# A change to a kernel

A Trainium2 kernel in raw Bass for eight cores. Each change is traced through the code before it is run; then its result is given, and at the end why.

## The inputs

From the reference program:

~~~python
kernel_name = 'mk_vit_tower_cls_d1_tok_img4096_r4_7762e8'
~~~

The reference program's inputs, by name, type and shape, before any split over the cores:

~~~text
x: float32 [32, 128, 64, 2]
cls_tok: float32 [1, 1, 1024]
L0_tok_log_dt: float32 [128, 2]
L0_tok_Lambda: float32 [64, 2]
L0_attn_wq: float32 [1024, 1024]
L0_attn_wk: float32 [256, 1024]
L0_attn_wv: float32 [256, 1024]
L0_attn_wo: float32 [1024, 1024]
L0_ffn_bases: int8 [4, 1024, 1024]
L0_ffn_alphas: float32 [4, 1024, 1]
~~~

## The kernel

This version passes the check below. Parts that the changes do not touch are left out, as marked.

~~~python
import math
from contextlib import ExitStack
import numpy as np
import concourse.bass as bass
from concourse import mybir
F32 = mybir.dt.float32
F32R = mybir.dt.float32r
BF16 = mybir.dt.bfloat16
ALU = mybir.AluOpType
ACT = mybir.ActivationFunctionType
AX = mybir.AxisListType
P = 128
NCORES = 8
BATCH = 32
NB = BATCH // NCORES
T = 128
H = T
D = 1024
NS = 64
IC = D // P
HD = 32
GROUPS = 4
KVW = 256
ROWS = NB * T
NA, NC, ND = 16, 8, 8
NBT = NC * ND
EPS_TOK = 1e-7
EPS_LN = 1e-5
TWO_PI = 2.0 * math.pi
MAGIC = 1.5 * 2.0**23
TURN = 6.283185
FAR = 1.0e30
ROOT_SCALE = HD ** -0.25
K = 4
OB = P // K
NPARTS = 3
PW = 256
RING = 4
PANELS = 14
V_PANEL, K_PANEL, Q_PANEL, O_PANEL, F_PANEL = 0, 1, 2, 6, 10
HC = 8
STEPS = H // HC
XK = 3
QUARTER = STEPS // 4
CW = 32
def host_constants(core):
# ... lines 47 to 50 left out
    exps = np.tile(e.astype(np.float32), (P, 1))
# ... lines 52 to 58 left out
    c["delta"] = np.tile(np.eye(OB, dtype=np.float32), (K, 1))
# ... lines 60 to 64 left out
    cos, sin = ROOT_SCALE * np.cos(emb).T, ROOT_SCALE * np.sin(emb).T
    sin = np.concatenate([-sin[: HD // 2], sin[HD // 2:]])
    c["rope"] = np.concatenate([np.tile(cos, (4, 1)), np.tile(sin, (4, 1))], axis=1).astype(np.float32)
    return c
def need(engine, semaphore, value):
    if value > 0:
        engine.wait_ge(semaphore, value)
def quarter_columns(t, blocks, quarter):
    return t[:, blocks, :].rearrange("p i (b q h) -> p i b q h", b=NB, q=4)[:, :, :, quarter, :]
def load_rows(sp, mem, io, steps, dst, loaded):
    for k in range(XK):
        sp.wait_ge(mem["tok_stored"][k], 16 * len(range(k, steps.stop, XK)))
    first, count = steps.start % QUARTER * HC * NB, len(steps) * HC * NB
    src = io["x_tok"][steps.start * HC:steps.stop * HC].rearrange("h b n -> (h b) n")
    sp.dma_start(dst[first:first + count, :], src).then_inc(loaded, 16)
def prelude(nc, mem, io, block, scope):
    CHUNKS = D // P
    PER = P // OB
    NBASE = 4
    DEEP = 3
    LATE = 6
    START = (0, 2 * QUARTER - 1, 3 * QUARTER - 1)
    SQUARE, NORM, RSTD = 1, 2, 5
    TURN_AFTER = (8, 11, STEPS - 1)
    HIGH_AFTER = (8, 12, STEPS - 1)
    LOW_AFTER = 11
    after = lambda i, lag: [t for t, first in enumerate(START) if min(first + lag, STEPS - 1) == i]
    before = lambda i, lag: [t for t, first in enumerate(START) if min(first + lag, STEPS) == i]
    PANEL_AFTER = (0, 1)
    SPLIT_AFTER = (9, 5)
    SECOND_LOW_AFTER = 9
    CHUNK_AFTER = {2: LATE, 5: LATE + 1}
    STORE_AFTER = {1: 2, 6: 3}
    ROWS_AFTER = {4: 0, 9: 1, 12: 2}
    A_QUARTERS = {1: 1, 4: 2, 7: 3}
    with ExitStack() as ctx:
        sb = lambda n, s, d=F32: ctx.enter_context(nc.sbuf_tensor(n, s, d))
        sem = lambda n: scope.enter_context(nc.semaphore(n))
        NE = ND + NC + NA
        NSMALL = 2 + NE + 11
# ... lines 105 to 114 left out
        SZ = {"D": H * ND, "C": H * NC, "A": H * NA}
        OFF = {"D": 0, "C": H * ND, "A": H * (ND + NC)}
# ... lines 117 to 131 left out
        inv = early(1, 11 * H, H)
        w1, w2 = early(1, 12 * H, H * NB), early(0, 0, H * NB)
        ut = early(0, H * NB, H * NB)
        m = sb("m", [P, 2, 2, H])
        cr = sb("cr", [P, 2, H])
        cp = sb("cp", [P, 2, H])
        U2 = sb("U2", [P, H * NB])
        work = sb("work", [P, 4 * DEEP, HC * NBT])
        B1, B2, G, G2 = ([work[:, DEEP * k + i, :] for i in range(DEEP)] for k in range(4))
        whole = work[:].rearrange("p k n -> p (k n)")
        PAIRS = HC // 2
        xk = [(mem["last_tokens"] if i == (STEPS - 1) % XK else sb(f"xk{i}", [P, PAIRS * NBT]))[:, 0:PAIRS * NBT]
              for i in range(XK)]
        NBLK = D // OB
# ... lines 146 to 161 left out
        pW = [ctx.enter_context(nc.psum_tensor(f"pW{i}", [P, IC, P], F32)) for i in range(2)]
# ... lines 163 to 165 left out
        pD = ctx.enter_context(nc.psum_tensor("pD", [P, H * ND], F32))
        pU = ctx.enter_context(nc.psum_tensor("pU", [P, 512], F32))
        pG = ctx.enter_context(nc.psum_tensor("pG", [P, 512], F32))
# ... lines 169 to 227 left out
        def tile_parts(t, half):
            i = slice(4 * half, 4 * half + 4)
            if t == 0:
                return mem["ch"][:, i, :], mem["cl"][:, i, :], pX[half][:, 0:4 * CW].rearrange("p (i c) -> p i c", i=4)
            return (quarter_columns(mem["th"], i, t - 1), quarter_columns(mem["tl"], i, t - 1),
                    pX[half].rearrange("p (i h b) -> p i b h", i=4, b=NB))
        tile_rows = lambda t: slice(0, CW) if t == 0 else slice(0, P)
        grid = lambda v, ne: v.rearrange("p (h e) -> p h e", e=ne)
        E0 = {"D": 0, "C": ND, "A": ND + NC}
        NEXP = {"D": ND, "C": NC, "A": NA}
# ... lines 238 to 240 left out
        A_CUTS = 4
        a_cut = lambda t, k: t[:, SZ["A"] // A_CUTS * k:SZ["A"] // A_CUTS * (k + 1)]
        def outer(v, n):
            e0, ne = E0[n], NEXP[n]
            return (v.unsqueeze(2).broadcast_to([P, H, ne]),
                    eshift[:, e0:e0 + ne].unsqueeze(1).broadcast_to([P, H, ne]))
        cut = lambda t, i, n: grid(t[:, i * HC * n:(i + 1) * HC * n], n)
        def b_product(C, Dd, i):
            return (cut(C, i, NC).unsqueeze(3).broadcast_to([P, HC, NC, ND]),
                    cut(Dd, i, ND).unsqueeze(2).broadcast_to([P, HC, NC, ND]))
        def g_product(U, A, i):
            return (cut(U, i, NB).unsqueeze(3).broadcast_to([P, HC, NB, NA]),
                    cut(A, i, NA).unsqueeze(2).broadcast_to([P, HC, NB, NA]))
        b_view = lambda t: t.rearrange("p (h c d) -> p h c d", h=HC, c=NC)
        g_view = lambda t: t.rearrange("p (h c a) -> p h c a", h=HC, c=NB)
        @block.sync
        def _(sp):
# ... lines 258 to 264 left out
            def store_weights(p):
                sp.wait_ge(wf_copied, 2 * p + 2)
                sp.dma_start(io["wf"][p], wfs[p % 2][:]).then_inc(wf_stored[p % 2], 16)
            store_weights(0)
            store_weights(1)
            for name in ("ident", "mask", "rope"):
                sp.dma_start(mem[name][:], io[name]).then_inc(mem["const_loaded"], 16)
            sp.dma_start(mem["xc"][:], io["cls"].partition_broadcast(P)).then_inc(mem["xc_loaded"], 16)
            def load_quarter(q):
                steps = range(QUARTER * q, QUARTER * (q + 1))
                if q < 2:
                    sp.wait_ge(wf_stored[q % 2], 32)
                    load_rows(sp, mem, io, steps, rows[q + 1], rows_loaded[q])
                else:
                    sp.wait_ge(turned, 2)
                    load_rows(sp, mem, io, steps if q == 2 else steps[:-1], mem["xn"][q - 2], mem["rows_loaded"][q - 2])
# ... lines 281 to 293 left out
        def _(pool):
            G_ = nc.gpsimd
            def load_bases(c):
                need(pool, wf_ready, c - NBASE + 1)
                pool.dma_start(base[c % NBASE][:], io["bases"][:, PER * c:PER * (c + 1)]).then_inc(
                    base_loaded[c % NBASE], 16)
# ... lines 300 to 304 left out
            def make_pick(chunks):
                cols = slice(NPARTS * PER * chunks.start, NPARTS * PER * chunks.stop)
                shape = [P, cols.stop - cols.start, OB]
                G_.tensor_tensor(pick[:, cols], deltab[:].unsqueeze(1).broadcast_to(shape),
                                 v[:, cols].unsqueeze(2).broadcast_to(shape), ALU.mult).then_inc(pick_ready, 1)
            pool.wait_ge(parts_ready, 1)
            make_pick(range(0, 2))
# ... lines 312 to 326 left out
            def scale_a2(quarter):
                v = a_cut(A2, quarter)
                G_.tensor_tensor(v, v, a_cut(mpart("A"), quarter), ALU.mult).then_inc(a2_scaled, 1)
# ... lines 330 to 333 left out
            def norm_parts(i):
                for t in before(i, RSTD):
                    r = tile_rows(t)
                    pool.wait_ge(var_ready, t + 1)
                    G_.tensor_tensor(rstd[r], var[r], mem["minus_half"][r], ALU.pow).then_inc(rstd_ready, 1)
# ... lines 339 to 361 left out
            def magnitudes(name):
                for e in range(NEXP[name]):
                    last = nc.scalar.activation(grid(mpart(name), NEXP[name])[:, :, e], a[:, 0, :], ACT.Exp,
                                                scale=eshift[:, E0[name] + e:E0[name] + e + 1])
                last.then_inc(mag_ready, 1)
            def copy_weights(n):
                p = n // 2
                act.wait_ge(wf_ready, n + 1)
                if n % 2 == 0:
                    need(act, wf_stored[p % 2], 16 * (p // 2))
                nc.scalar.activation(wfs[p % 2][:, :, P * (n % 2):P * (n % 2) + P], pW[min(n, LATE) % 2 if n < LATE else 1][:],
                                     ACT.Copy).then_inc(wf_copied, 1)
# ... lines 374 to 404 left out
            def high_parts(t):
                for half in range(2):
                    act.wait_ge(turned, 2 * t + half + 1)
                    high, _, source = tile_parts(t, half)
                    nc.scalar.activation(high, source, ACT.Copy).then_inc(high_ready, 1)
# ... lines 410 to 455 left out
        def _(dve):
            n = [0]
            def link(ins):
                n[0] += 1
                ins.then_inc(chain, 1)
                dve.wait_ge(chain, n[0])
            V = nc.vector
            dve.wait_ge(loaded, 32)
            V.tensor_tensor(lam2[:, 0:1], lam[:, 0:1], lam[:, 0:1], ALU.mult)
            link(V.tensor_tensor(lam2[:, 1:2], lam[:, 1:2], lam[:, 1:2], ALU.mult))
            V.tensor_tensor(lam2[:, 0:1], lam2[:, 0:1], lam2[:, 1:2], ALU.add)
            dve.wait_ge(dt_ready, 1)
            link(V.tensor_scalar(g[:, 0:1], lam[:, 0:1], 0.0, None, ALU.is_gt))
            for i in range(2):
                V.tensor_scalar(a[:, i, :], dt[:, i, :], lam[:, i:i + 1], None, ALU.mult)
            link(V.tensor_scalar(g[:, 4:5], g[:, 0:1], -2.0, 1.0, ALU.mult, ALU.add))
            link(V.tensor_scalar(z[:, 0], a[:], g[:, 4:5], None, ALU.mult))
            V.tensor_scalar(z[:, 1], z[:, 0], float(D), None, ALU.mult).then_inc(z_ready, 1)
# ... lines 474 to 476 left out
            for k, name in enumerate("DCA"):
                e = slice(E0[name], E0[name] + NEXP[name])
                last = V.tensor_scalar(eshift[:, e], exps[:, e], g[:, k + 1:k + 2], None, ALU.add)
            last.then_inc(a_ready, 1)
            dve.wait_ge(alpha_loaded, 32)
# ... lines 482 to 493 left out
            link(V.tensor_tensor(grid(pD[:], ND), *outer(turns_p, "D"), ALU.mult))
            link(V.tensor_scalar(k_d, pD[:], MAGIC, MAGIC, ALU.add, ALU.subtract))
            V.tensor_tensor(D2, pD[:], k_d, ALU.subtract).then_inc(d_phase, 1)
            dve.wait_ge(z_ready, 1)
            yv = pU[:].rearrange("p (s r h) -> p s r h", s=2, r=2)
            V.tensor_scalar(yv[:, 0], z[:, :, 1, :], 1.0 / TWO_PI, None, ALU.mult)
            link(V.tensor_scalar(yv[:, 1], z[:, :, 1, :], 0.5 / TWO_PI, None, ALU.mult))
            link(V.tensor_scalar(k_y, pU[:], MAGIC, MAGIC, ALU.add, ALU.subtract))
            V.tensor_tensor(phase_y[:], pU[:], k_y, ALU.subtract).then_inc(y_phase, 1)
            dve.wait_ge(a_phase, 1)
            V.tensor_scalar(whole[:, 0:SZ["A"]], A2, MAGIC, MAGIC, ALU.add, ALU.subtract).then_inc(a_round, 1)
            f_c = part("C")
            link(V.tensor_tensor(grid(f_c, NC), *outer(turns_p, "C"), ALU.mult))
            halves = [f_c[:, 512 * k:512 * k + 512] for k in range(2)]
            V.tensor_scalar(pU[:], halves[0], MAGIC, MAGIC, ALU.add, ALU.subtract)
            link(V.tensor_scalar(pG[:], halves[1], MAGIC, MAGIC, ALU.add, ALU.subtract))
            V.tensor_tensor(halves[0], halves[0], pU[:], ALU.subtract)
            link(V.tensor_tensor(halves[1], halves[1], pG[:], ALU.subtract))
# ... lines 512 to 516 left out
            dve.wait_ge(tanh2_ready, 2)
            V.tensor_scalar(ps, tanh, 1.0, None, ALU.add)
            link(V.tensor_scalar(qs, tanh, -1.0, 1.0, ALU.mult, ALU.add))
            dve.wait_ge(half2_ready, 1)
            link(V.tensor_tensor(ws, half2, ps, ALU.mult))
# ... lines 522 to 527 left out
            V.scalar_tensor_tensor(vs[:, 0], m[:, 0, 1], lam[:, 0:1], xs[:, 0], ALU.mult, ALU.subtract)
            V.scalar_tensor_tensor(vs[:, 1], m[:, 0, 1], lam[:, 1:2], xs[:, 1], ALU.mult, ALU.add)
            u_den = ps[:, 1]
            link(V.tensor_scalar(u_den, tanh2, -1.0, 1.0, ALU.mult, ALU.add))
            link(V.tensor_tensor(u_den, half2[:, 1], u_den, ALU.mult))
            link(V.tensor_tensor(u_den, u_den, tanh2, ALU.add))
            link(V.scalar_tensor_tensor(den, u_den, lam2[:, 0:1], root2, ALU.mult, ALU.add))
            link(V.tensor_tensor(ps[:, 0], den, qs[:, 0], ALU.mult))
            link(V.reciprocal(inv, ps[:, 0]))
            V.tensor_tensor(qs[:, 1], inv, qs[:, 1], ALU.mult)
            V.tensor_tensor(xs, m[:, :, 0], vs[:, 0:1].broadcast_to([P, 2, H]), ALU.mult)
            link(V.tensor_tensor(cr[:], m[:, :, 0], vs[:, 1:2].broadcast_to([P, 2, H]), ALU.mult))
            V.tensor_tensor(cp[:, 0], xs[:, 0], cr[:, 1], ALU.add)
            link(V.tensor_tensor(cp[:, 1], xs[:, 1], cr[:, 0], ALU.subtract))
            F = ws
            link(V.tensor_tensor(F, cp[:], qs[:, 1:2].broadcast_to([P, 2, H]), ALU.mult))
            per_image = lambda t: t.unsqueeze(2).broadcast_to([P, H, NB])
            wv = lambda t: grid(t, NB)
            dve.wait_ge(w_loaded, 48)
            V.scalar_tensor_tensor(wv(pU[:]), per_image(F[:, 1]), signs[:, 8:9], wv(w1), ALU.mult, ALU.mult)
# ... lines 548 to 558 left out
            def scale_a1(quarter):
                v = a_cut(A1[:], quarter)
                V.tensor_tensor(v, v, a_cut(mpart("A"), quarter), ALU.mult).then_inc(a1_scaled, 1)
            dve.wait_ge(a_sin, 1)
            scale_a1(0)
            def low_parts(t):
                for half in range(2):
                    dve.wait_ge(high_ready, 2 * t + half + 1)
                    high, low, source = tile_parts(t, half)
                    V.tensor_tensor(low, source, high.bitcast(F32), ALU.subtract).then_inc(low_ready, 1)
            for i in range(STEPS):
# ... lines 570 to 586 left out
                dve.wait_ge(g2_ready, i + 1)
                V.tensor_tensor(G[u], pG[:], G2[u], ALU.add).then_inc(g_ready, 1)
            low_parts(1)
            mem["low_of_last_rows"] = lambda: low_parts(2)
        @block.tensor
        def _(pe):
            def weights(n):
                pe.wait_ge(pick_ready, 1 if n < 2 else 2)
                pe.wait_ge(base_loaded[n % NBASE], 16 * (n // NBASE + 1))
                need(pe, wf_copied, n - 1 if n < LATE else n)
                for b in range(PER):
                    for i in range(IC):
                        for k in range(NPARTS):
                            last = nc.tensor.matmul(pW[n % 2 if n < LATE else 1][:, i, OB * b:OB * (b + 1)],
                                                    base[n % NBASE][:, b, P * i:P * (i + 1)],
                                                    pick[:, NPARTS * (PER * n + b) + k, :],
                                                    start=(k == 0), stop=(k == NPARTS - 1))
                last.then_inc(wf_ready, 1)
# ... lines 605 to 607 left out
            for i in range(STEPS):
# ... lines 609 to 613 left out
                for q in range(PAIRS):
                    for k, b in enumerate((B1, B2)):
                        for r in range(2):
                            h = 2 * q + r
                            last = nc.tensor.matmul(pK[i % 2][64 * r:64 * r + NB * NA, q * NBT:(q + 1) * NBT],
                                                    G[u][:, h * NB * NA:(h + 1) * NB * NA],
                                                    b[u][:, h * NBT:(h + 1) * NBT], start=(k == 0), stop=(k == 1))
                last.then_inc(multiplied, 1)
# ... lines 622 to 638 left out
UNIT = [(0, 0), (1, 0), (2, 0), (0, 1), (1, 1), (2, 1), (3, 0), (3, 1)]
UNITS = len(UNIT)
FIRST_UNITS = 3
KEY_PARTS = (slice(0, 2), slice(2, 4))
CLS = NB
VECTOR_SPLITS = range(F_PANEL - 1)
STATS = {"ns": "n", "ms": "m"}
ITEMS = ("x", "cv", "cvt", "ck", "ckt", "v", "k", "q", "o", "oc", "y", "f", "fc")
def schedule():
# ... lines 648 to 670 left out
    for u in range(UNITS + 1):
        for j in range(4):
            quarter = 4 * u + j - 1
            exponentials = [("ex", quarter // 4, quarter % 4)] if 0 <= quarter < 4 * UNITS else []
            if u < FIRST_UNITS or (u == FIRST_UNITS and j == 0):
                exponentials = [("ex", u, k) for k in first_exponentials[u, j]]
            turns = [("t", u - 1, j)] if u >= 1 else []
# ... lines 678 to 681 left out
            else:
                if u < UNITS:
                    s += {0: [("sc", u, 0), ("sc", u, 1)], 1: [], 2: [("sc", u, 3)], 3: []}[j]
                s += exponentials + turns if j == 0 else turns + (exponentials if j < 3 else [])
            if u >= 2 and j == 0:
                s += [("pv", u - 2)]
            if u >= 2 and j == 1:
                s += [("am", u - 2)]
            if u >= 1 and j == 1:
                s += [("on", u - 1), ("rb", u - 1)]
            if FIRST_UNITS <= u < UNITS and j == 1:
                s += [("sc", u, 2)]
            if u >= 2 and j == 1 + late:
                s += [("al", u - 2)]
            if u >= 2 and j == 2 + late:
                s += [("tl", u - 2)]
            if u >= 1 and j == 3:
                s += [("a", u - 1), ("ac", u - 1)]
            if j == 3:
                s += exponentials
            s += fill.get((u, j), [])
    last = UNITS - 1
    s += [("pv", last), ("m", 2)] + o(3, 0, 1) + [("am", last), ("al", last)] + o(3, 0, 2) + [("tl", last)]
    s += y(2)[:1] + o(3, 0, 3) + y(2)[1:]
    s += o(3, 1, 0) + [("split", 11), ("low", 11)] + o(3, 1, 1) + o(3, 1, 2) + o(3, 1, 3) + [("ms", 3)]
    s += [("f", 0, 0), ("m", 3), ("split", 12), ("f", 0, 1), ("low", 12), ("f", 0, 2), ("y", 3, 0), ("split", 13), ("f", 1, 0), ("y", 3, 1)]
    s += [("f", 1, 1), ("low", 13), ("fc",), ("f", 0, 3), ("f", 1, 2), ("f", 1, 3)]
    s += [("f", p, b) for p in range(2, 4) for b in range(NB)]
    return s
def banks_of(seq):
    attention = range(seq.index(("v", 0)), len(seq) - [step[0] for step in seq][::-1].index("pv"))
    bank, before, latest, turn = {}, {}, {}, 0
    for i, step in enumerate(seq):
        if step[0] in ITEMS:
            if step[0] == "k":
                bank[step], before[step] = 4 + step[1], None
                continue
            turn = (turn + 1) % (2 if i in attention else 4)
            bank[step], before[step] = turn, latest.get(turn)
            latest[turn] = step
    return bank, before
def place_of(panel):
    if panel < RING or panel == F_PANEL:
        return min(panel, RING)
    place = panel % RING if panel < F_PANEL else (panel - 1) % RING
    return {0: 1, 1: 0}.get(place, place)
def panel_of(step):
    kind = step[0]
    first = {"cv": V_PANEL, "v": V_PANEL, "ck": K_PANEL, "k": K_PANEL, "q": Q_PANEL, "o": O_PANEL, "f": F_PANEL, "fc": F_PANEL}
    if kind not in first:
        return None
    return first[kind] + (step[1] // 2 if kind == "q" else step[1] if kind in ("o", "f") else 0)
def transformer(nc, mem, io, block):
    SEQ = schedule()
    ITEM = {}
    for step in SEQ:
        if step[0] in ITEMS:
            ITEM[step] = len(ITEM)
    LAST_USE = {}
    for step, number in ITEM.items():
        if panel_of(step) is not None:
            LAST_USE[panel_of(step)] = number
    BANK, BEFORE = banks_of(SEQ)
    NORMS = {step: i for i, step in enumerate(s for s in SEQ if s[0] in ("n", "m"))}
    ROPES = {step: i for i, step in enumerate(s for s in SEQ if s[0] in ("k", "q"))}
    HIGHS = {step: i for i, step in enumerate(s for s in SEQ if s[0] in ("x", "al", "y"))}
    with ExitStack() as ctx:
        sb = lambda n, s, d=F32: ctx.enter_context(nc.sbuf_tensor(n, s, d))
        sem = lambda n: ctx.enter_context(nc.semaphore(n))
        stage, panel_loaded = mem["stage"], mem["panel_loaded"]
        wh = [mem[f"w{i}"][:, 0] for i in range(2)] + [sb(f"wh{i}", [P, IC, PW], F32R)[:] for i in range(2, RING)]
        wl = [mem[f"w{i}"][:, 1] for i in range(2)] + [sb(f"wl{i}", [P, IC, PW], F32R)[:] for i in range(2, RING)]
        ident, mask = mem["ident"], mem["mask"]
        rope = mem["rope"][:].rearrange("p (k t) -> p k t", k=2)
        x = sb("x", [P, NB, D])
        xc = mem["xc"]
        th, tl = mem["th"], mem["tl"]
        ctop = sb("ctop", [P, 2, CW])
        ch, cl = mem["ch"], mem["cl"]
        wsum = [sb(f"wsum{i}", [P, 2, PW]) for i in range(2)]
        xn = mem["xn"]
        stats = [sb(f"stats{i}", [P, 2, 6]) for i in range(2)]
        mv = [sb(f"mv{i}", [P, 2]) for i in range(2)]
        rstd = [sb(f"rstd{i}", [P, 1]) for i in range(2)]
        minus_half = mem["minus_half"]
        with ExitStack() as early:
            QT = early.enter_context(nc.sbuf_tensor("QT", [P, IC, ROWS], F32))
        after_queries = sb("after_queries", [P, 2, IC, PW], F32R)
        wh.append(after_queries[:, 0])
        wl.append(after_queries[:, 1])
        KT = sb("KT", [P, 2, ROWS])
        V = sb("V", [P, NB, KVW // HD, HD])
        rs = [sb(f"rs{i}", [P, ROWS]) for i in range(2)]
        TZ = T + 1
        pr = [sb(f"pr{i}", [P, 16 * TZ]) for i in range(2)]
        pt = [sb(f"pt{j}", [P, 4 * T]) for j in range(4)]
        ob = sb("ob", [P, 4 * T])
        top = [sb(f"top{i}", [P, 16]) for i in range(2)]
        sums = [sb(f"sums{i}", [P, 16]) for i in range(2)]
        ecls = [sb(f"ecls{i}", [P, 16]) for i in range(2)]
        rec = [sb(f"rec{i}", [P, 16]) for i in range(2)]
        kcls = sb("kcls", [P, 2])
        vcol = sb("vcol", [P, 2])
        vrow, krow = mem["last_tokens"][:, 0:KVW], mem["last_tokens"][:, KVW:2 * KVW]
        recb = mem["last_tokens"][:, 0:4 * T]
        pI = [ctx.enter_context(nc.psum_tensor(f"pI{i}", [P, ROWS], F32)) for i in range(2)]
        pS = [ctx.enter_context(nc.psum_tensor(f"pS{j}", [P, 4 * T], F32)) for j in range(4)]
        pT = ctx.enter_context(nc.psum_tensor("pT", [P, 4 * T], F32))
        pO = ctx.enter_context(nc.psum_tensor("pO", [P, 4 * T], F32))
        pR = pO
        item_banks = pI + pS
# ... lines 793 to 798 left out
        item_ready = sem("item_ready")
        item_taken = sem("item_taken")
        high_ready = sem("high_ready")
        cls_value = sem("cls_value")
# ... lines 803 to 805 left out
        key_ready = sem("key_ready")
        sin_done = sem("sin_done")
        roped = sem("roped")
        scored = sem("scored")
        masked = sem("masked")
# ... lines 811 to 823 left out
        stored = sem("stored")
        rotated = lambda step: (QT if step[0] == "q" else KT)[:, step[1], :]
        tile_cols = lambda b: slice(T * b, T * (b + 1))
        panel_cols = lambda p: slice(PW * p, PW * (p + 1))
        four = lambda bank: bank[:].rearrange("p (i t) -> p i t", i=4)
        def parts_of(step):
            kind = step[0]
            if kind == "al":
                b, kb = UNIT[step[1]]
                return [t[:, 4 * kb:4 * kb + 4, tile_cols(b)] for t in (th, tl)]
            blocks = slice(4 * step[2], 4 * step[2] + 4)
            if step[1] == CLS and kind == "y":
                return [t[:, blocks, :] for t in (ch, cl)]
            if kind == "x":
                return [quarter_columns(t, blocks, step[1]) for t in (th, tl)]
            return [t[:, blocks, tile_cols(step[1])] for t in (th, tl)]
        def source_of(step):
            if step[0] == "al":
                return four(ob)
            bank = item_banks[BANK[step]]
            if step[0] == "y" and step[1] == CLS:
                return bank[:, 0:4 * CW].rearrange("p (i t) -> p i t", i=4)
            if step[0] == "x":
                return bank[:].rearrange("p (i h b) -> p i b h", i=4, b=NB)
            return four(bank)
        with_zero = lambda t, j: t[:, 4 * TZ * j:4 * TZ * (j + 1)].rearrange("p (m k) -> p m k", m=4)
# ... lines 850 to 852 left out
        def _(sp):
            load_rows(sp, mem, io, range(STEPS - 1, STEPS), xn[1], mem["rows_loaded"][1])
            for n in range(2, PANELS):
# ... lines 856 to 859 left out
                if n == K_PANEL + 3:
                    for b in range(NB):
                        sp.dma_start(x[:, b, :], io["x_tok"][:, b, :]).then_inc(x_loaded, 16)
            stores = 0
            for step in SEQ:
                if step[0] == "f":
                    sp.wait_ge(item_taken, ITEM[step] + 1)
                    _, p, b = step
                    sp.dma_start(io["out"][b, :, panel_cols(p)], x[:, b, panel_cols(p)]).then_inc(stored, 16)
                    stores += 1
                elif step[0] == "fc":
                    sp.wait_ge(item_taken, ITEM[step] + 1)
                    sp.dma_start(io["out_cls"], xc[0:CW, 0:P]).then_inc(stored, 16)
                    stores += 1
            sp.wait_ge(stored, 16 * stores)
        def norm_rows(kind, tile):
            return slice(0, CW) if (kind, tile) == ("m", CLS) else slice(0, P)
        @block.gpsimd
        def _(pool):
# ... lines 879 to 882 left out
            for t in pr:
                nc.gpsimd.memset(t[:].rearrange("p (n k) -> p n k", k=TZ)[:, :, T:TZ], 0.0).then_inc(zeros_ready, 1)
            for step in SEQ:
                kind = step[0]
                if kind in STATS:
                    i = NORMS[STATS[kind], step[1]]
                    rows = norm_rows(STATS[kind], step[1])
                    pool.wait_ge(var_ready, i + 1)
                    nc.gpsimd.tensor_tensor(rstd[i % 2][rows, :], mv[i % 2][rows, 1:2], minus_half[rows, :],
                                            ALU.pow).then_inc(rstd_ready, 1)
                if kind == "low" and step[1] not in VECTOR_SPLITS:
                    n = step[1]
                    pool.wait_ge(split_high, n + 1)
                    if n - 1 in VECTOR_SPLITS:
                        pool.wait_ge(split_low, n)
                    for k in range(4):
                        c = slice(IC * PW // 4 * k, IC * PW // 4 * (k + 1))
                        last = nc.gpsimd.tensor_tensor(wl[place_of(n)].rearrange("p i n -> p (i n)")[:, c], stage[n % 2][:, c],
                                                       wh[place_of(n)].rearrange("p i n -> p (i n)")[:, c].bitcast(F32),
                                                       ALU.subtract)
                    last.then_inc(split_low, 1)
                elif kind == "sums":
                    n = step[1]
                    pool.wait_ge(panel_loaded[n % 2], 16 * (n // 2 + 1))
                    if n - O_PANEL >= 2:
                        pool.wait_ge(item_ready, ITEM["oc", n - O_PANEL - 2] + 1)
                    out = wsum[n % 2][:]
                    of_head = stage[n % 2][:].rearrange("p (k m n) -> p k m n", k=2, m=GROUPS)
                    for m in range(1, GROUPS):
                        done = sum_ready if m == GROUPS - 1 else sum_chain
                        if m > 1:
                            pool.wait_ge(sum_chain, (GROUPS - 2) * (n - O_PANEL) + m - 1)
                        nc.gpsimd.tensor_tensor(out, of_head[:, :, 0] if m == 1 else out, of_head[:, :, m],
                                                ALU.add).then_inc(done, 1)
                elif kind == "rb":
                    u = step[1]
                    pool.wait_ge(on_done, u + 1)
                    if u >= 1:
                        pool.wait_ge(spread_turned, u)
                    else:
                        pool.wait_ge(item_taken, ITEM["v", NB - 1] + 1)
                        pool.wait_ge(item_ready, ITEM["ckt",] + 1)
                    nc.gpsimd.tensor_copy(recb.rearrange("p (m j d) -> p m j d", m=4, j=4),
                                          rec[u % 2][:].rearrange("p (j m) -> p m j", m=4).unsqueeze(3)
                                          .broadcast_to([P, 4, 4, HD])).then_inc(spread, 1)
                elif kind in ("k", "q"):
                    r = ROPES[step]
                    if kind == "q":
                        pool.wait_ge(item_taken, ITEM[step] + 1)
                    else:
                        pool.wait_ge(key_ready, step[1] + 1)
                    both = lambda ap: ap.rearrange("p (b t) -> p b t", t=T)
                    sin = rope[:, 1:2, :].broadcast_to([P, NB, T])
                    nc.gpsimd.tensor_tensor(both(rs[r % 2][:]), both(rs[r % 2][:]), sin, ALU.mult).then_inc(sin_done, 1)
                    pool.wait_ge(sin_done, r + 1)
                    out = rotated(step)
                    nc.gpsimd.tensor_tensor(out, out, rs[r % 2][:],
                                            ALU.add if kind == "q" else ALU.subtract).then_inc(roped, 1)
        @block.scalar
        def _(act):
            for step in SEQ:
                kind = step[0]
                if kind == "split":
                    n = step[1]
                    act.wait_ge(panel_loaded[n % 2], 16 * (n // 2 + 1))
                    earlier = [k for k in range(n) if place_of(k) == place_of(n)]
                    if earlier:
                        act.wait_ge(item_ready, LAST_USE[earlier[-1]] + 1)
                    if n == F_PANEL:
                        act.wait_ge(scored, 4 * UNITS)
                    nc.scalar.activation(wh[place_of(n)].rearrange("p i n -> p (i n)"), stage[n % 2][:],
                                         ACT.Copy).then_inc(split_high, 1)
                elif kind in ("x", "y"):
                    act.wait_ge(item_ready, ITEM[step] + 1)
                    nc.scalar.activation(parts_of(step)[0], source_of(step), ACT.Copy).then_inc(high_ready, 1)
                elif kind == "ac":
                    u = step[1]
                    act.wait_ge(spread_turned, u + 1)
                    need(act, attended, u)
                    nc.scalar.activation(ob[:], pR[:], ACT.Copy).then_inc(spread_copied, 1)
                elif kind == "al":
                    kb = UNIT[step[1]][1]
                    act.wait_ge(divided, step[1] + 1)
                    if step[1] == 0:
                        act.wait_ge(item_ready, ITEM["q", 2 * GROUPS - 1] + 1)
                    nc.scalar.activation(parts_of(step)[0], source_of(step), ACT.Identity,
                                         bias=vcol[:, kb:kb + 1]).then_inc(high_ready, 1)
                elif kind == "ex":
                    _, u, j = step
                    par = u % 2
                    act.wait_ge(top_ready, 4 * u + j + 1)
# ... lines 974 to 989 left out
        def _(dve):
            V_ = nc.vector
            n = [0]
            def link(ins):
                n[0] += 1
                ins.then_inc(chain, 1)
                dve.wait_ge(chain, n[0])
            def statistics(step):
                kind, tile = STATS[step[0]], step[1]
                i = NORMS[kind, tile]
                src = xn[tile - 2] if kind == "n" else xc if tile == CLS else x[:, tile]
                rows = norm_rows(kind, tile)
                if kind == "n":
                    dve.wait_ge(mem["rows_loaded"][tile - 2], 16 if tile == 2 else 32)
                    if tile == 2:
                        dve.wait_ge(mem["tokens_multiplied"], T // HC)
                else:
                    dve.wait_ge(item_taken, ITEM[("oc", 3) if tile == CLS else ("o", 3, tile, 1)] + 1)
                for h in range(2):
                    last = V_.bn_stats(stats[i % 2][rows, h, :], src[rows, 512 * h:512 * h + 512])
                link(last)
                need(dve, xn_ready, i - 1)
                link(V_.bn_aggr(mv[i % 2][rows, :], stats[i % 2][rows]))
                V_.tensor_scalar(mv[i % 2][rows, 1:2], mv[i % 2][rows, 1:2], EPS_LN, None, ALU.add).then_inc(var_ready, 1)
            def norm(step):
                kind, tile = step
                i = NORMS[step]
                src = xn[tile - 2] if kind == "n" else xc if tile == CLS else x[:, tile]
                rows = norm_rows(kind, tile)
                earlier = [s for s, k in NORMS.items() if k == i - 2]
                if earlier:
                    dve.wait_ge(item_ready, ITEM[("x" if earlier[0][0] == "n" else "y", earlier[0][1], 1)] + 1)
                dve.wait_ge(rstd_ready, i + 1)
                V_.tensor_scalar(xn[i % 2][rows, :], src[rows], mv[i % 2][rows, 0:1], rstd[i % 2][rows, :], ALU.subtract,
                                 ALU.mult).then_inc(xn_ready, 1)
            def rotary(step):
                r, number = ROPES[step], ITEM[step]
                src = item_banks[BANK[step]]
                need(dve, roped, r - 1)
                both = lambda ap: ap.rearrange("p (b t) -> p b t", t=T)
                cos = rope[:, 0:1, :].broadcast_to([P, NB, T])
                V_.tensor_tensor(both(rotated(step)), both(src[:]), cos, ALU.mult)
                V_.stream_shuffle(rs[r % 2][:], src[:], [(i + HD // 2) % HD for i in range(HD)]).then_inc(item_taken, 1)
                if step[0] == "k":
                    dve.wait_ge(item_taken, number + 1)
                    V_.tensor_scalar(rotated(step), rotated(step), kcls[:, step[1]:step[1] + 1], -1.0,
                                     ALU.subtract, ALU.mult).then_inc(key_ready, 1)
            for step in SEQ:
                kind = step[0]
                number = ITEM.get(step)
                bank = item_banks[BANK[step]] if number is not None else None
                if kind in STATS:
                    statistics(step)
                    if step == ("ns", 2):
                        mem["low_of_last_rows"]()
                elif kind in ("n", "m"):
                    norm(step)
                elif kind == "low" and step[1] in VECTOR_SPLITS:
                    panel = step[1]
                    dve.wait_ge(split_high, panel + 1)
                    if panel == 2:
                        dve.wait_ge(split_low, 2)
                    if panel - 1 not in VECTOR_SPLITS:
                        dve.wait_ge(split_low, panel)
                    V_.tensor_tensor(wl[place_of(panel)].rearrange("p i n -> p (i n)"), stage[panel % 2][:],
                                     wh[place_of(panel)].rearrange("p i n -> p (i n)").bitcast(F32),
                                     ALU.subtract).then_inc(split_low, 1)
                elif kind in ("x", "y", "tl"):
                    if kind == "tl":
                        step = ("al", step[1])
                    dve.wait_ge(high_ready, HIGHS[step] + 1)
                    hi, lo = parts_of(step)
                    src = source_of(step)
                    if kind == "tl":
                        kb = UNIT[step[1]][1]
                        V_.scalar_tensor_tensor(lo, src, vcol[:, kb:kb + 1], hi.bitcast(F32), ALU.add,
                                                ALU.subtract).then_inc(attended, 1)
                    else:
                        V_.tensor_tensor(lo, src, hi.bitcast(F32), ALU.subtract).then_inc(item_taken, 1)
                elif kind == "sc":
                    _, u, j = step
                    par = u % 2
                    dve.wait_ge(scored, 4 * u + j + 1)
                    if u >= 2:
                        dve.wait_ge(pt_ready, 4 * (u - 2) + j + 1)
                    v = quarter_of(pr[par], j)
                    V_.tensor_tensor(v, four(pS[j]), mask[:].unsqueeze(1).broadcast_to([P, 4, T]),
                                     ALU.add).then_inc(masked, 1)
                    dve.wait_ge(masked, 4 * u + j + 1)
                    dve.wait_ge(zeros_ready, 2)
                    V_.tensor_reduce(tops(top[par], j), with_zero(pr[par], j), AX.X, ALU.min).then_inc(top_ready, 1)
                elif kind == "on":
                    u = step[1]
                    par = u % 2
                    dve.wait_ge(ecls_ready, u + 1)
                    dve.wait_ge(exped, 4 * u + 4)
                    link(V_.tensor_tensor(ecls[par][:], sums[par][:], ecls[par][:], ALU.add))
                    need(dve, spread, u - 1)
                    V_.reciprocal(rec[par][:], ecls[par][:]).then_inc(on_done, 1)
                elif kind == "am":
                    dve.wait_ge(spread_copied, step[1] + 1)
                    dve.wait_ge(pv_done, step[1] + 1)
                    V_.tensor_tensor(ob[:], pO[:], ob[:], ALU.mult).then_inc(divided, 1)
                elif number is not None:
                    dve.wait_ge(item_ready, number + 1)
                    if kind in ("cv", "ck"):
                        dve.wait_ge(mem["tok_stored"][(STEPS - 1) % XK], 16 * len(range((STEPS - 1) % XK, STEPS, XK)))
                        V_.tensor_copy((vrow if kind == "cv" else krow)[:], bank[:, 0:KVW]).then_inc(item_taken, 1)
                    elif kind in ("cvt", "ckt"):
                        src = bank[:, 0:2 * P].rearrange("p (k t) -> p k t", k=2)[:, :, 0]
                        if kind == "ckt":
                            V_.tensor_scalar(kcls[:], src, ROOT_SCALE, None, ALU.mult).then_inc(item_taken, 1)
                        else:
                            V_.tensor_copy(vcol[:], src).then_inc(item_taken, 1)
                            dve.wait_ge(item_taken, number + 1)
                            V_.tensor_copy(ctop[:], vcol[:].unsqueeze(2).broadcast_to([P, 2, CW])).then_inc(cls_value, 1)
                    elif kind == "v":
                        dve.wait_ge(item_taken, ITEM["cv",] + 1)
                        by_head = lambda t: t.rearrange("p (h d) -> p h d", d=HD)
                        V_.tensor_tensor(V[:, step[1], :, 0:HD], by_head(bank[:, 0:KVW]), by_head(vrow[:]),
                                         ALU.subtract).then_inc(item_taken, 1)
                    elif kind in ("k", "q"):
                        rotary(step)
                    elif kind in ("o", "f"):
                        p, b = step[1:3]
                        res = x[:, b, panel_cols(p)]
                        if kind == "o":
                            dve.wait_ge(x_loaded, 16 * NB)
                        V_.tensor_tensor(res, bank[:, 0:PW], res, ALU.add).then_inc(item_taken, 1)
                    else:
                        width = PW if kind == "oc" else P
                        c0 = PW * step[1] if kind == "oc" else 0
                        res = xc[0:CW, c0:c0 + width]
                        V_.tensor_tensor(res, bank[0:CW, 0:width], res, ALU.add).then_inc(item_taken, 1)
        @block.tensor
        def _(pe):
            pe.wait_ge(const_loaded, 48)
            def three(out, lhs, rhs, blocks=range(IC)):
                for i in blocks:
                    for k, (a, b) in enumerate(((0, 0), (0, 1), (1, 0))):
                        last = nc.tensor.matmul(out, lhs(a, i), rhs(b, i), start=(i == blocks.start and k == 0),
                                                stop=(i == blocks.stop - 1 and k == 2))
                return last
            X = (th, tl)
            C = (ch, cl)
            def key_part(block, quarters):
                W = (wh[place_of(K_PANEL)], wl[place_of(K_PANEL)])
                out = item_banks[BANK["k", block]][:].rearrange("p (b q h) -> p b q h", b=NB, q=4)[:, :, quarters, :]
                rows = [t[:].rearrange("p i (b q h) -> p i b q h", b=NB, q=4)[:, :, :, quarters, :] for t in X]
                c = slice(P * block, P * block + P)
                return three(out, lambda k, i: W[k][:, i, c], lambda k, i: rows[k][:, i])
            def item(step):
                kind, number = step[0], ITEM[step]
                bank = item_banks[BANK[step]]
                if BEFORE[step] is not None:
                    pe.wait_ge(item_taken, ITEM[BEFORE[step]] + 1)
                panel = panel_of(step)
                if panel is not None:
# ... lines 1148 to 1151 left out
                    W = (wh[place_of(panel)], wl[place_of(panel)])
                if kind in ("x", "y"):
                    _, tile, half = step
                    norm = ("n" if kind == "x" else "m", tile)
                    pe.wait_ge(xn_ready, NORMS[norm] + 1)
                    rows = CW if kind == "y" and tile == CLS else P
                    for i in range(4):
                        c = (4 * half + i) * P
                        last = nc.tensor.transpose(bank[:, i * rows:(i + 1) * rows],
                                                   xn[NORMS[norm] % 2][0:rows, c:c + P], ident[0:rows, 0:rows])
                elif kind in ("cv", "ck"):
                    if kind == "ck":
                        pe.wait_ge(mem["early_low"], 2)
                        pe.wait_ge(mem["tokens_evicted"], STEPS)
                    last = three(bank[:, 0:KVW], lambda k, i: C[k][:, i, 0:1].broadcast_to([P, P]), lambda k, i: W[k][:, i, :])
                elif kind in ("cvt", "ckt"):
                    pe.wait_ge(item_taken, ITEM[kind[:2],] + 1)
                    row = vrow if kind == "cvt" else krow
                    for kb in range(2):
                        last = nc.tensor.transpose(bank[:, P * kb:P * (kb + 1)], row[:, P * kb:P * (kb + 1)], ident[:])
                elif kind == "v":
                    pe.wait_ge(item_taken, ITEM["x", 3, 1] + 1)
                    last = three(bank[:, 0:KVW], lambda k, i: X[k][:, i, tile_cols(step[1])], lambda k, i: W[k][:, i, :])
                elif kind == "k":
# ... lines 1176 to 1179 left out
                elif kind in ("o", "f"):
# ... lines 1181 to 1184 left out
                    else:
                        pe.wait_ge(item_taken, ITEM["y", b, 1] + 1)
                    last = three(bank[:, 0:PW], lambda k, i: X[k][:, i, tile_cols(b)], lambda k, i: W[k][:, i, :], blocks)
                elif kind == "oc":
# ... lines 1189 to 1193 left out
                else:
                    pe.wait_ge(item_taken, ITEM["y", CLS, 1] + 1)
                    last = three(bank[0:CW, 0:P], lambda k, i: C[k][:, i, :], lambda k, i: W[k][:, i, 0:P])
                last.then_inc(item_ready, 1)
            for step in SEQ:
# ... lines 1199 to 1205 left out
                elif kind == "sc":
# ... lines 1207 to 1209 left out
                    b, kb = UNIT[u]
                    pe.wait_ge(roped, ROPES["q", 4 * kb + 3] + 1)
                    need(pe, masked, 4 * u)
                    for m in range(4):
# ... lines 1214 to 1243 left out
def build(nc, io):
    with ExitStack() as ctx:
        io["x_tok"] = nc.dram_tensor("x_tok", [H, NB, D], F32, kind="Internal").ap()
        io["wf"] = nc.dram_tensor("wf", [D // PW, P, IC, PW], F32, kind="Internal").ap()
        mem = {"stage": [ctx.enter_context(nc.sbuf_tensor(f"stage{i}", [P, IC * PW], F32)) for i in range(2)],
               "panel_loaded": [ctx.enter_context(nc.semaphore(f"panel_loaded{i}")) for i in range(2)]}
        for name, shape in (("xc", [P, D]), ("ident", [P, P]), ("mask", [P, T]), ("rope", [P, 2 * T]), ("minus_half", [P, 1])):
            mem[name] = ctx.enter_context(nc.sbuf_tensor(name, shape, F32))
        with ExitStack() as early:
            mem["mag"] = early.enter_context(nc.sbuf_tensor("mag", [P, 2 * IC * PW], F32))
            mem["base"] = [early.enter_context(nc.sbuf_tensor(f"base{i}", [P, IC * ROWS], BF16)) for i in range(4)]
        for name, shape in (("w0", [P, 2, IC, PW]), ("th", [P, IC, ROWS]), ("tl", [P, IC, ROWS]), ("w1", [P, 2, IC, PW]),
                            ("ch", [P, IC, CW]), ("cl", [P, IC, CW])):
            mem[name] = ctx.enter_context(nc.sbuf_tensor(name, shape, F32R))
        mem["last_tokens"] = ctx.enter_context(nc.sbuf_tensor("last_tokens", [P, HC * NBT], F32))
        mem["xn"] = [ctx.enter_context(nc.sbuf_tensor(f"xn{i}", [P, D], F32)) for i in range(2)]
        for name in ("const_loaded", "xc_loaded", "split_high", "split_low"):
            mem[name] = ctx.enter_context(nc.semaphore(name))
        mem["tok_stored"] = [ctx.enter_context(nc.semaphore(f"tok_stored{i}")) for i in range(XK)]
        mem["rows_loaded"] = [ctx.enter_context(nc.semaphore(f"rows_loaded{i}")) for i in range(2)]
# ... lines 1264 to 1266 left out
def kernel(x, cls_tok, L0_tok_log_dt, L0_tok_Lambda, L0_attn_wq, L0_attn_wk, L0_attn_wv, L0_attn_wo,
# ... lines 1268 to 1279 left out
    for c in range(NCORES):
        bases = turn(turn(f(L0_ffn_bases), c, 1), c, 2)
        alphas = turn(f(L0_ffn_alphas), c, 1)
        arrays = {
            "W": lay(f(x)[NB * c:NB * (c + 1)].transpose(3, 2, 1, 0)).reshape(P, H * NB),
            "log_dt": lay(f(L0_tok_log_dt).T),
            "cls": lay(turn(f(cls_tok).reshape(D), c, 0)),
# ... lines 1287 to 1291 left out
        arrays["small"] = lay(np.concatenate([np.tile(f(L0_tok_Lambda), (2, 1)), arrays["small"]], axis=1))
# ... lines 1293 to 1295 left out
    for name, a in cores[0].items():
        io[name] = nc.dram_tensor("in_" + name, a.shape, mybir.dt.from_np(a.dtype), kind="ExternalInput").ap()
    io["out"] = nc.dram_tensor("out_tokens", (NB, T, D), F32, kind="ExternalOutput").ap()
    io["out_cls"] = nc.dram_tensor("out_cls", (CW, P), F32, kind="ExternalOutput").ap()
# ... lines 1300 to 1307 left out
~~~

## The check

Each version is built for the chip and then run in the instruction-level simulator with its race detector on. The run must end, and the outputs must be finite and agree with the reference within bounds. A version can fail by a data race, a semaphore race, a deadlock, NaN or inf, wrong values, a read of memory that it has not written, or a refusal by the build. The simulator fills memory that was never written with NaN and refuses most reads of bytes that still belong to an earlier tile.

## Change 1, to the kernel above

~~~diff
--- before.py
+++ after.py
@@ -744,6 +744,7 @@
     BANK, BEFORE = banks_of(SEQ)
     NORMS = {step: i for i, step in enumerate(s for s in SEQ if s[0] in ("n", "m"))}
     ROPES = {step: i for i, step in enumerate(s for s in SEQ if s[0] in ("k", "q"))}
+    LAST_ROPE = list(ROPES)[-1]
     HIGHS = {step: i for i, step in enumerate(s for s in SEQ if s[0] in ("x", "al", "y"))}
     with ExitStack() as ctx:
         sb = lambda n, s, d=F32: ctx.enter_context(nc.sbuf_tensor(n, s, d))
@@ -925,7 +926,7 @@
                     nc.gpsimd.tensor_copy(recb.rearrange("p (m j d) -> p m j d", m=4, j=4),
                                           rec[u % 2][:].rearrange("p (j m) -> p m j", m=4).unsqueeze(3)
                                           .broadcast_to([P, 4, 4, HD])).then_inc(spread, 1)
-                elif kind in ("k", "q"):
+                elif kind in ("k", "q") and step != LAST_ROPE:
                     r = ROPES[step]
                     if kind == "q":
                         pool.wait_ge(item_taken, ITEM[step] + 1)
@@ -1034,6 +1035,13 @@
                     dve.wait_ge(item_taken, number + 1)
                     V_.tensor_scalar(rotated(step), rotated(step), kcls[:, step[1]:step[1] + 1], -1.0,
                                      ALU.subtract, ALU.mult).then_inc(key_ready, 1)
+                if step == LAST_ROPE:
+                    dve.wait_ge(item_taken, number + 1)
+                    dve.wait_ge(roped, r)
+                    sin = rope[:, 1:2, :].broadcast_to([P, NB, T])
+                    V_.tensor_tensor(both(rs[r % 2][:]), both(rs[r % 2][:]), sin, ALU.mult).then_inc(sin_done, 1)
+                    dve.wait_ge(sin_done, r + 1)
+                    V_.tensor_tensor(rotated(step), rotated(step), rs[r % 2][:], ALU.add).then_inc(roped, 1)
             for step in SEQ:
                 kind = step[0]
                 number = ITEM.get(step)
~~~

### Trace

1. Hunks in order:
 - `LAST_ROPE = list(ROPES)[-1]` names the last "k"/"q" step of `SEQ`.
 - The pool branch gains `and step != LAST_ROPE`, which drops its waits on `item_taken` and `sin_done`, two operations on `rs[r % 2]`, `rope` and `rotated(step)`, and one increment each of `sin_done` and `roped`.
 - `rotary` on Vector gains three waits (`item_taken`, `roped`, `sin_done`) and those two operations, with both increments.

2. Which step is last? There are 2 k steps and 8 q steps, so r runs 0 to 9. `schedule` is partly left out, but `place_of(4)` is 1, the place of K_PANEL, and the split of panel 4 waits `item_ready` for the last use of panel 1. Panel 4 serves q4 and q5, and the three engines walk `SEQ` in order, so both k steps precede q4. `LAST_ROPE` is therefore a q, with r = 9. The fixed `ALU.add` agrees with the pool's `ALU.add if kind == "q"`, and `rotated` gives `QT`.

3. Names and scope. `both`, `r`, `number` and `rope` are bound in `rotary` or around it; `sin_done` and `roped` belong to `transformer`. The new `if` stands after the k block inside `rotary`, so it runs once, at r = 9.

4. Counts of `roped`. Pool ropes r = 0, 1, ..., 8 give 1, 2, ..., 9. Vector at r = 9 first meets `need(dve, roped, r - 1)`, at least 8, so pool rope 7, the previous user of `rs[1]`, has finished. It then waits `roped` at 9, which only nine pool increments can meet, and its own increment makes 10. The tensor engine's wait `ROPES["q", 4 * kb + 3] + 1` still reaches 10 for kb = 1 if q7 is last. A middle trip, q3 at r = 5, asks 6, pool increments only.

5. Can `sin_done` be met by the wrong increment? Pool rope 8 waits `sin_done` at 9 before it issues the operation that brings `roped` to 9. Vector increments `sin_done` only after `roped` at 9, so its increment is the tenth and no pool wait is pending. The Vector wait at 10 needs nine pool increments plus its own. Both semaphores now have two writers, but one hands over to the other through a wait.

6. Are the reads after writes on Vector guarded? The cosine product writes `QT`; then `stream_shuffle` writes `rs[1]` and increments `item_taken`. The Trainium skill warns that Vector's drain does not make a same-engine read after write safe and that a semaphore does. `dve.wait_ge(item_taken, number + 1)` is that semaphore for the shuffle; the cosine product is earlier in the strict FIFO, with the shuffle between. The sine product increments `sin_done`, and `dve.wait_ge(sin_done, r + 1)` stands before the add reads `rs[1]`. Both pairs are covered.

7. Could Vector stall for ever at `roped` 9? It needs pool rope 8, which needs `item_taken` for the preceding q, raised earlier by Vector itself. Pool steps before it include "rb" 0, which needs `on_done`, issued by the "on" just ahead in `SEQ`, and the v and ckt items, and "sums" 6 or 7, which needs a stage panel whose predecessor 4 or 5 is split before its q item. None of these depends on Vector work after the last rope. The fill of the schedule is left out, but the printed waits point backwards.

8. What did the removed pool wait on `item_taken` also protect? Later pool writes are `rstd` (after `var_ready`), `recb` (after `on_done` and `spread_turned`, or the v and ckt items), `wsum` (after `panel_loaded` and item waits), and `wl`. Panel 10's `wl` lies in `after_queries`, over `QT`: pool waits `split_high` at 11, and ACT waits `scored` at 32 before that split. Scoring with kb = 1 follows `roped` at 10, so Vector's final write to `QT` is behind it too.

9. Operand legality. All operands are F32 in SBUF, viewed as [128, 4, 128] or [128, 512]. The sine view is the `rope[:, 1:2, :]` broadcast, the same form as the cosine. Two SBUF inputs starting in different quadrants would be the hang hazard; `rs`, `rope` and `QT` all start at partition 0. No PSUM operand is added, and the bank's `item_taken` release still follows the shuffle, its last reader. No memory is allocated.

10. Weighing: the riskiest new access is the in-place add into `QT` beside the tensor engine's reads. It is closed by `pe.wait_ge(roped, ROPES["q", 4 * kb + 3] + 1)`, with Vector's increment as the tenth. The handover of the two semaphores closes at `dve.wait_ge(roped, r)`. The arithmetic is unchanged, so the forecast is a pass; the residual doubt is the unseen schedule.

Verdict before the run: it passes the check (chance of passing: 90 in 100).

### Result

The version passed the check. It also gave the right result on a Trainium2 chip.

## Why change 1 passed

A near version failed with a semaphore race:

~~~text
SemaphoreRace: DVE (I-2569) increments semaphore 184:sin_done from 9 to 10 and is not ordered after Pool (I-1929)'s wait for it >= 9, which can be met by Pool (I-1927) (incremented it to 9) and also by this update: on hardware the wait may pass after either.
~~~

From that version to this one:

~~~diff
--- before.py
+++ after.py
@@ -1038,8 +1038,8 @@
                 if step == LAST_ROPE:
                     dve.wait_ge(item_taken, number + 1)
+                    dve.wait_ge(roped, r)
                     sin = rope[:, 1:2, :].broadcast_to([P, NB, T])
                     V_.tensor_tensor(both(rs[r % 2][:]), both(rs[r % 2][:]), sin, ALU.mult).then_inc(sin_done, 1)
                     dve.wait_ge(sin_done, r + 1)
-                    dve.wait_ge(roped, r)
                     V_.tensor_tensor(rotated(step), rotated(step), rs[r % 2][:], ALU.add).then_inc(roped, 1)
             for step in SEQ:
~~~

The risky place is the handover of two counters to a second writer. `sin_done` and `roped` were raised only by Pool; now Vector adds the tenth count to each. Pool still waits on `sin_done` for every earlier rope with `pool.wait_ge(sin_done, r + 1)`, so Vector's increment must be ordered after the last such wait or after the increments which that wait counts, or that wait can be met by either engine.

`dve.wait_ge(roped, r)`, with r = 9, keeps it right because it stands before the sine product. Pool passes its wait for `sin_done` at 9 before it issues the rotation that brings `roped` to 9, so Vector's `.then_inc(sin_done, 1)` follows that wait.

The near version had the same wait lower, between the `sin_done` wait and the add. It still ordered the `roped` increment, but the sine product was ordered only after `item_taken` and the earlier `need(dve, roped, r - 1)`, that is `roped` at 8. The message names exactly this: Vector's increment "from 9 to 10" is not ordered after Pool's wait for 9. The rule is that an increment which another engine's wait does not count, but which is able to meet it, must be ordered after that wait or after the increments that the wait counted; the message shows one ordered after neither.

The trace in hindsight. Step 5 decided it: Pool's wait at 9 precedes the operation that raises `roped` to 9, and Vector raises `sin_done` only after that. The near version's message bears out that this order was the point at risk. Recounted: two k and eight q steps give r from 0 to 9, and nine Pool increments precede Vector's tenth on each counter. Step 2's order of k before q, and step 7's claim that no Pool work before rope 8 depends on later Vector work, rested partly on left-out lines of `schedule`; the pass settles that this run neither hung nor gave wrong values. Step 8's protection of `QT` under `after_queries` was not reported against. The chip result is stated separately as right.

To carry over. When the last turn of a loop moves to another engine and keeps raising the same semaphores, check that its first increment on each is ordered after the old engine's last wait on that semaphore or after the increments which that wait counts, not only that the final count is right.
